# A change to a kernel

A Trainium2 kernel in raw Bass. Each change is traced through the code before it is run; then its result is given, and at the end why.

## The inputs

From the reference program:

~~~python
kernel_name = 'mk_adaln_ffn_d4_seqx_r8_0c1dc2'
~~~

The reference program's inputs, by name, type and shape:

~~~text
x: float32 [32, 32, 512]
itok_B_78_3631: int32 [32]
itok_Bx16_0_63: int32 [32, 16]
itok_B_207_1644: int32 [32]
itok_B_3_7: int32 [32]
itok_B_0_4: int32 [32]
L0_cond_log_dt: float32 [32]
L0_cond_C: float32 [32, 64, 2]
L0_cond_log_A_real: float32 [32, 64]
L0_cond_A_imag: float32 [32, 64]
L0_cond_D: float32 [32]
L0_ffn_Wg: float32 [1376, 512]
L0_ffn_Wu: float32 [1376, 512]
L0_ffn_Wd: float32 [512, 1376]
L0_ffn_ag: float32 [1376]
L0_ffn_au: float32 [1376]
L0_ffn_ad: float32 [512]
L1_cond_Wq: float32 [4096, 512]
L1_cond_Wk: float32 [1024, 512]
L1_cond_Wv: float32 [1024, 512]
L1_cond_Wo: float32 [512, 4096]
L1_cond_q_norm_w: float32 [128]
L1_cond_k_norm_w: float32 [128]
L1_cond_k_cache: float32 [64, 32, 8, 128]
L1_cond_v_cache: float32 [64, 32, 8, 128]
L1_ffn_gate_w: float32 [8, 512]
L1_ffn_gate_b: float32 [8]
L1_ffn_expert_w: float32 [8, 512, 512]
L1_ffn_expert_b: float32 [8, 512]
L2_cond_A: float32 [8, 512, 16]
L2_cond_B: float32 [8, 16, 512]
L2_ffn_W: float32 [512, 512]
L2_ffn_b: float32 [512]
L2_ffn_A: float32 [16, 16, 512]
L2_ffn_B: float32 [16, 512, 16]
L2_ffn_probs: float32 [16]
L3_cond_weight: float32 [512, 512]
L3_cond_lora_A: float32 [5, 512, 32]
L3_cond_lora_B_w: float32 [512, 32]
L3_ffn_w_gate: float32 [1376, 512]
L3_ffn_w_up: float32 [1376, 512]
L3_ffn_w_down: float32 [512, 1376]
~~~

## The kernel

This version passes the check below. Parts that the changes do not touch are left out, as marked.

~~~python
from contextlib import ExitStack
import numpy as np
import concourse.bass as bass
from concourse import mybir
F32 = mybir.dt.float32
F32R = mybir.dt.float32r
I32 = mybir.dt.int32
BF16 = mybir.dt.bfloat16
ALU = mybir.AluOpType
ACT = mybir.ActivationFunctionType
AX_X = mybir.AxisListType.X
P = 128
B, S, H = 32, 32, 512
TOK = B * S
HALF = TOK // 2
# ... lines 16 to 19 left out
LO_N, HI_N = 32, H // 32
D = 128
HQ, HK = 32, 8
REP = HQ // HK
PAGES, PSIZE, NPP = 64, 32, 16
CACHE = NPP * PSIZE
KEYS = CACHE + S
VCH = CACHE // P
GROUPS = (HQ + HK) // REP
TT = TOK // P
# ... lines 30 to 38 left out
ATT_SCALE = 1.0 / float(np.sqrt(D))
# ... lines 40 to 62 left out
def early(n, k):
    return isinstance(n, int) and n < k
def at(i, n=1):
    return bass.ds(i, n)
def f32(ap):
    return ap.bitcast(F32)
# ... lines 69 to 72 left out
    def sb(self, name, shape, dt=F32):
        return self.ctx.enter_context(self.nc.sbuf_tensor(name, shape, dt))
    def ps(self, name, shape):
        return self.ctx.enter_context(self.nc.psum_tensor(name, shape, F32))
    def sem(self, name):
        handle = self.ctx.enter_context(self.nc.semaphore(name))
        self.used.append(handle.num)
        return handle
def three_passes(nc, out, w_hi, w_lo, x_hi, x_lo, start, stop):
    nc.tensor.matmul(out, w_hi, x_hi, start=start, stop=False)
    nc.tensor.matmul(out, w_hi, x_lo, start=False, stop=False)
    return nc.tensor.matmul(out, w_lo, x_hi, start=False, stop=stop)
# ... lines 85 to 92 left out
        for part in (PI_1, PI_2, PI_3):
# ... lines 94 to 100 left out
def setup_phase(nc, d, g):
    with ExitStack() as ctx:
# ... lines 103 to 116 left out
        low = c.sb("s_low", [P, S, LO_N])
# ... lines 118 to 130 left out
        with nc.Block() as block:
            @block.sync
            def _(sp):
# ... lines 134 to 146 left out
                for n, src in enumerate(("L1_cond_q_norm_w", "L1_cond_k_norm_w")):
                    sp.dma_start(nw[:, n, :], d[src].rearrange("(a s) -> a s", a=1).to_broadcast([P, D])).then_inc(in_m, 16)
# ... lines 149 to 151 left out
                for q in range(NPP // VCH):
                    sp.dma_start(g["vpage"][q * PSIZE:(q + 1) * PSIZE, :], d["vpages"][q:q + 1, :].to_broadcast([PSIZE, B * VCH])).then_inc(in_m, 16)
# ... lines 154 to 291 left out
def conv_phase(nc, d, g, following):
    AHEAD = KT - 1
    SG = 4
# ... lines 295 to 297 left out
    with ExitStack() as ctx:
# ... lines 299 to 307 left out
        with nc.Block() as block:
# ... lines 309 to 320 left out
            def _(act):
                for t in range(steps):
                    act.wait_ge(masked, t + 1)
                    nc.scalar.activation(places(xh, t), y[t % 2][:].rearrange("p s m b -> p m s b"), ACT.Copy).then_inc(hi_done, 1)
# ... lines 325 to 329 left out
            def _(dve):
                mask = g["lmask"][:].rearrange("p (o m) b -> p o m b", o=1).to_broadcast([P, SG, KT, B])
                for t in range(steps):
# ... lines 333 to 335 left out
                    nc.vector.tensor_tensor(y[t % 2][:], acc[t % 2][:], mask, ALU.mult).then_inc(masked, 1)
                    dve.wait_ge(hi_done, t + 1)
                    nc.vector.tensor_tensor(places(xl, t), y[t % 2][:].rearrange("p s m b -> p m s b"), f32(places(xh, t)), ALU.subtract).then_inc(lo_done, 1)
# ... lines 339 to 356 left out
class WeightStream:
# ... lines 358 to 365 left out
        self.ahead = False
# ... lines 367 to 370 left out
    def high_part(self, act, t, u, i):
# ... lines 372 to 374 left out
        self.nc.scalar.activation(self.hi[u % 2], self.raw[u % 2], ACT.Copy).then_inc(self.w_hi, 1)
    def low_part(self, pool, t, u, i):
        pool.wait_ge(self.w_hi, t + 1)
        self.nc.gpsimd.tensor_tensor(self.lo[u % 2], self.raw[u % 2], f32(self.hi[u % 2]), ALU.subtract).then_inc(self.w_ready, 1)
    def to_ternary(self, dve, t, u, i):
# ... lines 380 to 383 left out
        for n, (above, below) in enumerate(self.thresholds):
# ... lines 385 to 390 left out
            self.nc.vector.scalar_tensor_tensor(self.hi[u % 2][:, cols], raw, above, sign, ALU.is_gt, ALU.subtract).then_inc(self.w_ready, 1)
# ... lines 392 to 399 left out
        self.ahead = True
# ... lines 401 to 409 left out
def gate_up_phase(nc, d, g, hh, hl, tag, w, func, gate_scale, up_scale, following, gate_room, vector_first=None, scalar_last=None):
# ... lines 411 to 413 left out
    with ExitStack() as ctx:
# ... lines 415 to 420 left out
        with nc.Block() as block:
# ... lines 422 to 426 left out
            def _(act):
                def gate(t, u, i):
# ... lines 429 to 431 left out
                    nc.scalar.activation(sg[u], acc[u][:, 0, :], func, scale=gate_scale(t)).then_inc(gated, 1)
                def step(t, u, i):
                    if not ternary:
# ... lines 435 to 438 left out
                        elif not isinstance(t, int):
# ... lines 440 to 455 left out
            def _(dve):
                def hidden(t, u, i):
# ... lines 458 to 463 left out
                    nc.vector.tensor_tensor(tl, hf, f32(th), ALU.subtract).then_inc(h_done, 1)
                    dve.wait_ge(h_done, 2 * t + 2)
                def step(t, u, i):
                    if ternary:
                        if early(t, 1):
                            if not w.ahead:
                                w.to_ternary(dve, 0, 0, 0)
                                w.to_ternary(dve, 1, 1, 0)
                        elif not isinstance(t, int):
# ... lines 473 to 488 left out
            def _(pe):
                def product(t, u, i):
# ... lines 491 to 493 left out
                    for n in range(2):
                        for k in range(KT):
                            cols = slice(n * W + k * P, n * W + (k + 1) * P)
                            for half in range(2):
                                out = acc[u][:, n, half * HALF:(half + 1) * HALF]
                                x_h, x_l = (m[:, k, half * HALF:(half + 1) * HALF] for m in (xh, xl))
# ... lines 500 to 502 left out
                                else:
                                    last = three_passes(nc, out, w.hi[u][:, cols], w.lo[u][:, cols], x_h, x_l, k == 0, k == KT - 1)
                    last.then_inc(w.used, 1)
                run_steps(pe, IT, 2, product)
def accumulate_phase(nc, d, g, tag, w, moving, finish, produce=None, load_extra=None, first=None, vector_first=None,
                     side=None, store=None, following=None, token_major=False):
    n_k, unroll, ternary = w.n_k, w.unroll, w.thresholds
    with ExitStack() as ctx:
# ... lines 511 to 515 left out
        low_on_gpsimd = [m for m in range(KT) if finish.low and finish.whole and m % 2]
        with nc.Block() as block:
            @block.sync
            def _(sp):
                def step(t, u, i):
                    if not (w.ahead and early(t, 2)):
# ... lines 522 to 533 left out
            def _(act):
# ... lines 535 to 538 left out
                if finish.high:
                    for m in range(KT):
# ... lines 541 to 544 left out
                        finish.high(m, acc[:, m, :]).then_inc(high_done, 1)
            @block.gpsimd
            def _(pool):
# ... lines 548 to 551 left out
                for m in low_on_gpsimd:
                    pool.wait_ge(high_done, m + 1)
                    finish.low(nc.gpsimd, m, acc[:, m, :]).then_inc(low_done_g, 1)
            @block.vector
            def _(dve):
# ... lines 557 to 573 left out
                def low(m):
                    if finish.low and m not in low_on_gpsimd:
                        dve.wait_ge(high_done, m + 1)
                        finish.low(nc.vector, m, acc[:, m, :]).then_inc(low_done, 1)
                for m in range(KT):
                    if finish.whole:
                        dve.wait_ge(sums, m + 1)
                        finish.whole(m, acc[:, m, :]).then_inc(whole_done, 1)
                        if m:
                            low(m - 1)
                    else:
                        low(m)
                if finish.whole:
                    low(KT - 1)
            @block.tensor
            def _(pe):
                if first:
                    first(pe, acc)
                def product(t, u, i):
# ... lines 593 to 595 left out
                    opens = isinstance(t, int) and t == 0 and not first
                    closes = isinstance(t, int) and t == n_k - 1
                    for m in range(KT):
                        cols = slice(m * P, (m + 1) * P)
                        for half in range(2):
                            out = acc[:, m, half * HALF:(half + 1) * HALF]
                            x_h, x_l = moving(t, u, i, 2 * m + half if token_major else half)
                            if token_major:
                                last = three_passes(nc, out, x_h, x_l, w.hi[u % 2], w.lo[u % 2], opens, closes)
# ... lines 605 to 607 left out
                            else:
                                last = three_passes(nc, out, w.hi[u % 2][:, cols], w.lo[u % 2][:, cols], x_h, x_l, opens, closes)
# ... lines 610 to 626 left out
class Finish:
    def __init__(self, whole=None, high=None, low=None):
        self.whole, self.high, self.low = whole, high, low
def onto_residual(nc, g, scalar, batch_major=True, split=True):
# ... lines 631 to 638 left out
    return Finish(whole=whole, high=lambda m, acc: nc.scalar.activation(xh[:, m, :], resid[:, m, :], ACT.Copy),
                  low=lambda eng, m, acc: eng.tensor_tensor(xl[:, m, :], resid[:, m, :], f32(xh[:, m, :]), ALU.subtract))
def resident(hi, lo):
    def moving(t, u, i, half):
        cols = slice(half * HALF, (half + 1) * HALF)
        if isinstance(t, int):
# ... lines 645 to 647 left out
def project_phase(nc, d, g, cache):
    xh, xl = g["xh"], g["xl"]
    W = REP * D
    V_GROUPS = HK // REP
# ... lines 652 to 655 left out
    with ExitStack() as ctx:
# ... lines 657 to 660 left out
        sq = c.sb("q_sq", [P, REP, D])
        ss, rt, rs = ([c.sb(f"q_{x}{n}", [P, REP]) for n in range(2)] for x in ("ss", "rt", "rs"))
        qn, qc, qs, qr = ([c.sb(f"q_{x}{n}", [P, REP, D]) for n in range(2)] for x in ("qn", "qc", "qs", "qr"))
        st = [c.sb(f"q_st{n}", [P, BPT, REP, S]) for n in range(2)]
        vs = [c.sb(f"q_vs{n}", [P, W]) for n in range(2)]
        eps = c.sb("q_eps", [P, 1])
        acc = [c.ps(f"q_acc{n}", [P, REP, D]) for n in range(ACC)]
        tp = [c.ps(f"q_tp{n}", [P, REP, P]) for n in range(2)]
# ... lines 669 to 678 left out
        def rotary_steps(eng, step):
            for slot in range(2):
                for tile in range(TT):
                    step(slot, slot, tile, slot * TT + tile, 0)
            with eng.Fori(1, HK // 2) as i:
                for slot in range(2):
                    for tile in range(TT):
                        step(i * 2 + slot, slot, tile, i * (2 * TT) + (slot * TT + tile), 0)
# ... lines 687 to 689 left out
        with nc.Block() as block:
            @block.sync
            def _(sp):
                def load(grp, slot):
                    sp.dma_start(raw[slot][:], d["w1_qkv"][at(grp)].rearrange("o p (k m) -> (o p) k m", k=KT)).then_inc(w_in[slot], 16)
                load(0, 0)
                load(1, 1)
                cache.load_keys(sp, 0, 0)
                def step(grp, slot, tile, n, table):
                    if tile == 1 and not (isinstance(grp, int) and grp + 2 >= n_groups):
                        sp.wait_ge(w_ready, (grp + 1) * KT)
                        load(grp + 2, slot)
# ... lines 702 to 713 left out
            def weight_piece(grp, tile):
                return tile - 1 if 1 <= tile <= KT and not (isinstance(grp, int) and grp + 1 >= n_groups) else None
            @block.gpsimd
            def _(pool):
                def low_part(grp, slot, k):
                    pool.wait_ge(w_hi, grp * KT + k + 1)
                    nc.gpsimd.tensor_tensor(wl[slot][:, k], raw[slot][:, k], f32(wh[slot][:, k]), ALU.subtract).then_inc(w_ready, 1)
                def step(grp, slot, tile, n, table):
# ... lines 722 to 725 left out
                    tab = g["rope_c"][:, table, tile, :].rearrange("p (o n) -> p o n", o=1).to_broadcast([P, REP, D])
                    nc.gpsimd.tensor_tensor(qc[u][:], qn[u][:], tab, ALU.mult).then_inc(cosed, 1)
                    k = weight_piece(grp, tile)
                    if k is not None:
                        low_part(grp + 1, 1 - slot, k)
                for k in range(KT):
                    low_part(0, 0, k)
                cache.take_rows(pool, 0, 0)
                for j in range(VCH):
                    cache.load_values(0, j)
# ... lines 736 to 739 left out
            def _(act):
                act.wait_ge(eps_set, 1)
                def high_part(grp, slot, k):
                    if k == 0:
                        act.wait_ge(w_in[slot], (grp - slot) * 8 + 16)
                        if not early(grp, 2):
                            act.wait_ge(done, (grp - 1) * TT)
                    nc.scalar.activation(wh[slot][:, k], raw[slot][:, k], ACT.Copy).then_inc(w_hi, 1)
                def evacuate(n, u):
# ... lines 749 to 751 left out
                    nc.scalar.activation(st[u][:].rearrange("p b r s -> p r b s"),
                                         tp[u][:].rearrange("p r (b s) -> p r b s", b=BPT), ACT.Copy).then_inc(staged, 1)
                def step(grp, slot, tile, n, table):
# ... lines 755 to 762 left out
                    if k is not None:
                        high_part(grp + 1, 1 - slot, k)
# ... lines 765 to 767 left out
                    nc.scalar.activation(rt[u][:], ss[u][:], ACT.Sqrt, bias=eps[:], scale=1.0 / D).then_inc(rooted, 1)
# ... lines 769 to 775 left out
                for n in range(NV):
# ... lines 777 to 779 left out
                    nc.scalar.activation(vs[n % 2][:], acc[n % ACC][:].rearrange("p r d -> p (r d)"), ACT.Copy).then_inc(v_staged, 1)
            @block.vector
            def _(dve):
                nc.vector.memset(eps[:], RMS_EPS).then_inc(eps_set, 1)
                hd = D // 2
# ... lines 785 to 802 left out
                def step(grp, slot, tile, n, table):
# ... lines 804 to 815 left out
                    nc.vector.tensor_tensor(qn[u][:], acc[tile % ACC][:], rs[u][:].rearrange("p (r o) -> p r o", o=1).to_broadcast([P, REP, D]),
# ... lines 817 to 820 left out
                    for half in range(2):
                        tab = g["rope_s"][:, table, tile, half * hd:(half + 1) * hd].rearrange("p (o n) -> p o n", o=1).to_broadcast([P, REP, hd])
# ... lines 823 to 827 left out
            def _(pe):
                pe.wait_ge(row_sums, 1)
                nc.tensor.matmul(p_tot[:, 0:3], ones[:], tot[:], start=True, stop=True).then_inc(totals, 1)
                def project(grp, slot, tile, n):
                    if tile == 0:
                        pe.wait_ge(w_ready, (grp + 1) * KT)
                    if not early(n, ACC):
                        if isinstance(n, int) and n >= NQ + ACC:
# ... lines 836 to 838 left out
                    for k in range(KT):
                        rows = slice(tile * P, (tile + 1) * P)
                        last = three_passes(nc, acc[tile % ACC][:].rearrange("p r d -> p (r d)"), xh[:, k, rows], xl[:, k, rows],
                                            wh[slot][:, k], wl[slot][:, k], k == 0, k == KT - 1)
                    last.then_inc(done, 1)
                def transpose(n, u):
# ... lines 845 to 847 left out
                    for r in range(REP):
                        last = nc.tensor.transpose(tp[u][:, r, :], qr[u][:, r, :], g["ident"][:])
                    last.then_inc(turned, 1)
                def step(grp, slot, tile, n, table):
                    project(grp, slot, tile, n)
# ... lines 853 to 859 left out
class CacheLoads:
    def __init__(self, nc, c, d, g):
        self.nc, self.d, self.g = nc, d, g
        self.keys = [c.sb("a_kb0", [P, NPP, HK, PSIZE])]
        self.values = [c.sb("a_vb0", [P, VCH, HK * D])]
        self.rows = [c.sb(f"a_vidx{n}", [P, VCH], I32) for n in range(2)]
        self.k_in, self.v_in = ([c.sem(f"att_{x}{n}") for n in range(2)] for x in ("k_in", "v_in"))
        self.rows_taken, self.gate = c.sem("att_rows_taken"), c.sem("att_gate_pool")
    def second_slot(self, c):
        self.keys.append(c.sb("a_kb1", [P, NPP, HK, PSIZE]))
        self.values.append(c.sb("a_vb1", [P, VCH, HK * D]))
    def load_keys(self, sp, b, s, slot_free=None):
        pages = self.nc.values_load_multi_w_load_instructions(
            self.g["bt"][0:1, bass.ds(b * NPP, NPP)], engines=[mybir.EngineType.SP], min_val=0, max_val=PAGES - 1,
            skip_runtime_bounds_check_because="the block table names pages of the cache")[1]
        if slot_free:
            slot_free()
        for j in range(NPP):
            sp.dma_start(self.keys[s][:, j].rearrange("p h k -> p (h k)"),
                         self.d["kT_pages"][bass.ds(pages[j], 1)].rearrange("o p f -> (o p) f")).then_inc(self.k_in[s], 16)
    def take_rows(self, pool, b, s):
        self.nc.gpsimd.tensor_copy(self.rows[s][:], self.g["vrow"][:, bass.ds(b * VCH, VCH)]).then_inc(self.rows_taken, 1)
        pool.wait_ge(self.rows_taken, b + 1)
        pool.sem_inc(self.gate, 1)
    def load_values(self, s, j):
        self.nc.gpsimd.indirect_dma_start(self.values[s][:, j, :], None, self.d["v_rows"],
                                          bass.IndirectOffsetOnAxis(ap=self.rows[s][:, j:j + 1], axis=0)).then_inc(self.v_in[s], 16)
def attention_phase(nc, d, g, cache):
    G = REP * S
    assert G == P
    with ExitStack() as ctx:
        c = Core(nc, ctx)
        cache.second_slot(c)
        kb, vb, k_in, v_in = cache.keys, cache.values, cache.k_in, cache.v_in
        qk = [c.sb(f"a_qk{n}", [P, GROUPS, G]) for n in range(2)]
        vn = [c.sb(f"a_vn{n}", [S, HK * D]) for n in range(2)]
        mask = [c.sb(f"a_mask{n}", [P, KEYS]) for n in range(2)]
# ... lines 897 to 904 stand in the diff
        tpm = [c.ps(f"a_tpm{n}", [P, VCH, G]) for n in range(2)]
        tpn = c.ps("a_tpn", [S, 2, G])
        oo = c.ps("a_oo", [P, 2, G])
        length_taken = c.sem("att_length_taken")
        qk_in, vn_in, stored = ([c.sem(f"att_{x}{n}") for n in range(2)] for x in ("qk_in", "vn_in", "stored"))
# ... lines 910 to 919 stand in the diff
            with eng.Fori(1, B // 2 - 1) as i:
                for u in range(TURN):
                    step(i * TURN + u, u, i, True)
# ... lines 923 to 928 stand in the diff
            return (n + by, u + by, i) if u + by < TURN else (n + by, u + by - TURN, i + 1)
        with nc.Block() as block:
            @block.sync
            def _(sp):
                def load(b, s):
                    if not early(b, 1):
                        cache.load_keys(sp, b, s, None if early(b, 2) else lambda: sp.wait_ge(mixed, (b - 1) * HK))
                    sp.dma_start(qk[s][:], g["qk_scr"][at(b)].rearrange("o p g r -> (o p) g r")).then_inc(qk_in[s], 16)
                    sp.dma_start(vn[s][:], g["v_scr"][bass.ds(b * S, S), :]).then_inc(vn_in[s], 16)
                def store(b, s):
                    sp.wait_ge(o_moved, (b + 1) * HK)
                    sp.dma_start(g["o_scr"][at(b)].rearrange("o p r -> (o p) r"), ob[s][:].rearrange("p h r -> p (h r)")).then_inc(stored[s], 16)
                load(0, 0)
                load(1, 1)
                with sp.Fori(1, B // 2) as i:
                    for s in range(2):
                        load(i * 2 + s, s)
                        store(i * 2 + (s - 2), s)
                for s in range(2):
                    store(B - 2 + s, s)
                    sp.wait_ge(stored[s], 16 * (B // 2))
            @block.gpsimd
            def _(pool):
# ... lines 952 to 997 stand in the diff
                        act.wait_ge(normed, n - 1)
                    v = u % 2
# ... lines 1000 to 1012 stand in the diff
                    dve.wait_ge(mixed, n + 1)
# ... lines 1014 to 1024 stand in the diff
                    dve.wait_ge(length_taken, b + 1)
                    if not early(b, 2):
# ... lines 1027 to 1037 stand in the diff
                    if h == 0:
                        dve.wait_ge(masked, i * 2 + s + 1)
                    dve.wait_ge(scored, n + 1)
# ... lines 1041 to 1081 stand in the diff
                    if not early(n, 2):
                        pe.wait_ge(moved_m, n - 1)
                        pe.wait_ge(moved_n, n - 1)
                    for j in range(VCH):
                        nc.tensor.transpose(tpm[v][:, j, :], pn[v][:, j * P:(j + 1) * P], g["ident"][:])
                    nc.tensor.transpose(tpn[:, v, :], pn[v][:, CACHE:KEYS], g["ident"][:]).then_inc(turned, 1)
                def mix(n, u, s, h, i):
                    v = u % 2
                    if h == 0:
                        pe.wait_ge(v_in[s], (i + 1) * (16 * VCH))
                        pe.wait_ge(vn_in[s], (i + 1) * 16)
                    pe.wait_ge(moved_m, n + 1)
                    pe.wait_ge(moved_n, n + 1)
# ... lines 1095 to 1107 stand in the diff
                    step(u, u, 0)
                with pe.Fori(1, B // 2) as i:
# ... lines 1110 to 1118 stand in the diff
        c = Core(nc, ctx)
        ring = [c.sb(f"wo_o{n}", [P, B, P]) for n in range(2)]
        mh, ml = ([c.sb(f"wo_{x}{n}", [P, TOK], F32R) for n in range(2)] for x in ("mh", "ml"))
        o_in = [c.sem(f"wo_o_in{n}") for n in range(2)]
        def load_extra(sp, t, u, i, made):
            if u % REP:
                return
            s = u // REP
            if not early(t, 2 * REP):
                sp.wait_ge(made, (t - REP) * 2)
            sp.dma_start(ring[s][:], g["o_scr"][:, :, bass.ds(t * S, P)].rearrange("b p r -> p b r")).then_inc(o_in[s], 16)
        def produce(dve, t, u, i, made):
            s, r = u // REP, u % REP
            if r == 0:
                dve.wait_ge(o_in[s], (i + 1) * 16)
            src = ring[s][:, :, r * S:(r + 1) * S]
            hi, lo = (m[u % 2][:].rearrange("p (b s) -> p b s", b=B) for m in (mh, ml))
            nc.vector.tensor_copy(hi, src).then_inc(made, 1)
            dve.wait_ge(made, t * 2 + 1)
            nc.vector.tensor_tensor(lo, src, f32(hi), ALU.subtract).then_inc(made, 1)
        def moving(t, u, i, tile):
            cols = slice(tile * P, (tile + 1) * P)
            return mh[u % 2][:, cols], ml[u % 2][:, cols]
        copied = Finish(high=lambda m, acc: nc.scalar.activation(xt[:, 2 * m:2 * m + 2, :].rearrange("p t f -> p (t f)"), acc, ACT.Copy))
        accumulate_phase(nc, d, g, "wo", w, moving, copied, produce=produce, load_extra=load_extra, token_major=True)
class LowRankWeights:
    PARTS = (("w2_b", KT * P), ("w3_la", KT * 2 * P), ("w3_wb", (KT + 2) * H))
    def __init__(self, nc, kept):
        self.hi = [kept.sb(f"lr_hi_{n}", [P, w], F32R) for n, w in self.PARTS]
        self.lo = [kept.sb(f"lr_lo_{n}", [P, w], F32R) for n, w in self.PARTS]
        self.fold_hi, self.fold_lo = kept.sb("lr_fold_hi", [P, H], F32R), kept.sb("lr_fold_lo", [P, H], F32R)
    def stage(self, c):
        self.a = c.sb("lr_a", [P, KT, P])
        self.fa = c.sb("lr_fa", [P, KT, 2 * P])
        self.wb = c.sb("lr_wb", [P, KT + 2, H])
        self.mixed = c.sb("lr_mixed", [P, 2, P])
# ... lines 1155 to 1165 left out
def route_phase(nc, d, g, xt, slot_of, tile_expert, x_slots, lr, probs, old_semaphores):
    E = EXPERTS
    with ExitStack() as ctx:
# ... lines 1169 to 1171 left out
        before, ones = c.sb("r_before", [P, P]), c.sb("r_ones", [P, P])
# ... lines 1173 to 1177 left out
        mx, taken, slot = (c.sb(f"r_{x}", [P, TT]) for x in ("mx", "taken", "slot"))
# ... lines 1179 to 1189 left out
        with nc.Block() as block:
# ... lines 1191 to 1203 left out
            def _(pe):
# ... lines 1205 to 1211 left out
                for half in range(2):
                    pe.wait_ge(x_even, 2 * half + 2)
                    pe.wait_ge(x_odd, 2 * half + 2)
                    cols = slice(half * HALF, (half + 1) * HALF)
# ... lines 1216 to 1234 left out
                for j in range(2):
                    last = nc.tensor.matmul(p_fold[:], lr.mixed[:, j, :], lr.wb[:, KT + j, :], start=False, stop=j == 1)
                last.then_inc(folding, 1)
            @block.vector
            def _(dve):
# ... lines 1240 to 1272 left out
                first = start[:, 0:E].rearrange("p (o e) -> p o e", o=1).to_broadcast([P, TT, E])
                chain(nc.vector.scalar_tensor_tensor(place[:], first, float(P), place[:], ALU.mult, ALU.add))
                tt(place[:], place[:], sel[:], ALU.mult)
                chain(nc.vector.reduce_sum(slot[:], place[:], AX_X))
                nc.vector.tensor_copy(slot_of[:], slot[:]).then_inc(placed, 1)
# ... lines 1278 to 1282 left out
                for j in range(2):
                    tsc(lr.mixed[:, j, :], p_fold[:, j * P:(j + 1) * P], probs[:, j:j + 1], None, ALU.mult, ALU.bypass)
                dve.sem_inc(weighted, 1)
                dve.wait_ge(fold_hi, 1)
                nc.vector.tensor_tensor(lr.fold_lo[:], p_fold[:], f32(lr.fold_hi[:]), ALU.subtract).then_inc(fold_lo, 1)
            @block.scalar
            def _(act):
                for t in range(0, TT, 2):
                    act.wait_ge(turned, t + 1)
                    nc.scalar.activation(x_t[:, :, t * P:(t + 1) * P], px[0][:], ACT.Copy).then_inc(x_even, 1)
                for half in range(2):
                    cols = slice(half * HALF, (half + 1) * HALF)
                    act.wait_ge(products, half + 1)
                    nc.scalar.activation(z_t[:, cols], pz_t[:, cols], ACT.Copy).then_inc(moved, 1)
                for n in range(len(lr.PARTS)):
                    act.wait_ge(lr.part_in[n], 16)
                    nc.scalar.activation(lr.hi[n][:], lr.raw[n][:], ACT.Copy).then_inc(part_hi, 1)
                act.wait_ge(folding, 1)
                nc.scalar.activation(lr.fold_hi[:], p_fold[:], ACT.Copy).then_inc(fold_hi, 1)
            @block.gpsimd
            def _(pool):
# ... lines 1304 to 1308 left out
                for n in range(len(lr.PARTS)):
                    pool.wait_ge(part_hi, n + 1)
                    nc.gpsimd.tensor_tensor(lr.lo[n][:], lr.raw[n][:], f32(lr.hi[n][:]), ALU.subtract).then_inc(part_lo, 1)
def expert_phase(nc, d, g, slots, tile_expert, x_slots, y_slots):
    W = KT * H
    PIECES = [slice(h * W // 2, (h + 1) * W // 2) for h in range(2)]
    CUT = W // 8
    with ExitStack() as ctx:
# ... lines 1317 to 1322 left out
        xh, xl = ([part[n].rearrange("p (k s) -> p k s", k=KT) for n in range(2)] for part in (slots.hi, slots.lo))
        px = [c.ps(f"e_px{n}", [P, KT, P]) for n in range(2)]
        py = [c.ps(f"e_py{n}", [P, H]) for n in range(2)]
# ... lines 1326 to 1333 left out
        with nc.Block() as block:
# ... lines 1335 to 1352 left out
            def _(act):
                def high_parts(t, u, i):
                    for h, piece in enumerate(PIECES):
# ... lines 1356 to 1358 left out
                        nc.scalar.activation(wh[u][:, piece], raw[u][:, piece], ACT.Copy).then_inc(w_hi, 1)
                    act.wait_ge(turned, t + 1)
                    nc.scalar.activation(xh[u], px[u][:], ACT.Copy).then_inc(x_hi, 1)
                run_steps(act, SLOT_TILES, 2, high_parts)
            @block.gpsimd
            def _(pool):
                def low_part(t, u, i):
                    for h, piece in enumerate(PIECES):
                        cols = slice(piece.start, piece.start + CUT)
                        pool.wait_ge(w_hi, t * 2 + (h + 1))
                        nc.gpsimd.tensor_tensor(wl[u][:, cols], raw[u][:, cols], f32(wh[u][:, cols]), ALU.subtract).then_inc(w_lo_g, 1)
# ... lines 1370 to 1378 left out
            def _(dve):
# ... lines 1380 to 1388 left out
                def step(t, u, i):
                    for h, piece in enumerate(PIECES):
                        cols = slice(piece.start + CUT, piece.stop)
                        dve.wait_ge(w_hi, t * 2 + (h + 1))
                        nc.vector.tensor_tensor(wl[u][:, cols], raw[u][:, cols], f32(wh[u][:, cols]), ALU.subtract).then_inc(w_lo, 1)
                    dve.wait_ge(x_hi, t + 1)
                    nc.vector.tensor_tensor(xl[u], px[u][:], f32(xh[u]), ALU.subtract).then_inc(x_lo, 1)
# ... lines 1396 to 1400 left out
            def _(pe):
                def product(t, u):
# ... lines 1403 to 1405 left out
                    for k in range(KT):
                        cols = slice(k * H, (k + 1) * H)
# ... lines 1408 to 1410 left out
                        last = three_passes(nc, py[u][:], xh[u][:, k, :], xl[u][:, k, :], wh[u][:, cols], wl[u][:, cols], k == 0, k == KT - 1)
# ... lines 1412 to 1424 left out
def collect_phase(nc, g, slot_of, y_slots):
    resid, xh, xl = g["resid"], g["xh"], g["xl"]
    with ExitStack() as ctx:
# ... lines 1428 to 1432 left out
        def low_part(eng, t):
            cols = slice(t * P, (t + 1) * P)
            return eng.tensor_tensor(xl[:, :, cols], resid[:, :, cols], f32(xh[:, :, cols]), ALU.subtract)
        with nc.Block() as block:
# ... lines 1437 to 1453 left out
            def _(dve):
                for t in range(TT):
                    cols = slice(t * P, (t + 1) * P)
# ... lines 1457 to 1462 left out
            def _(act):
                for t in range(TT):
                    cols = slice(t * P, (t + 1) * P)
                    act.wait_ge(added, t + 1)
                    nc.scalar.activation(xh[:, :, cols], resid[:, :, cols], ACT.Copy).then_inc(x_hi, 1)
def low_rank_phase(nc, d, g, lr, bias, following):
    xh, xl, resid = g["xh"], g["xl"], g["resid"]
    (b_hi, b_lo), (a_hi, a_lo), (w_hi, w_lo) = (lr.parts(n) for n in range(3))
    halves = [slice(n * HALF, (n + 1) * HALF) for n in range(2)]
    LAST = (2, 3, 0, 1)
    with ExitStack() as ctx:
# ... lines 1474 to 1481 left out
        with nc.Block() as block:
# ... lines 1483 to 1486 left out
            def _(pe):
                for cols in halves:
                    for k in range(KT):
                        last = three_passes(nc, acc[:, 0, cols], b_hi[:, k, :], b_lo[:, k, :], xh[:, k, cols], xl[:, k, cols], k == 0, k == KT - 1)
                    last.then_inc(down_sums, 1)
                for n, cols in enumerate(halves):
                    pe.wait_ge(down_lo, n + 1)
                    for m in range(KT):
                        rows = slice(m * P, (m + 1) * P)
                        three_passes(nc, acc[:, m, cols], lr.fold_hi[:, rows], lr.fold_lo[:, rows], lh[:, 0, cols], ll[:, 0, cols],
                                     True, True).then_inc(up_sums, 1)
                for n, cols in enumerate(halves):
                    for j in range(2):
                        for k in range(KT):
                            pe.wait_ge(x_lo_odd if k % 2 else x_lo_even, n * 2 + k // 2 + 1)
                            last = three_passes(nc, acc[:, j, cols], a_hi[:, k, j * P:(j + 1) * P], a_lo[:, k, j * P:(j + 1) * P],
                                                xh[:, k, cols], xl[:, k, cols], k == 0, k == KT - 1)
                        last.then_inc(low_sums, 1)
                for m in LAST:
                    rows = slice(m * P, (m + 1) * P)
                    for n, cols in enumerate(halves):
                        if m < 2:
                            pe.wait_ge(low_masked, n * 2 + m + 1)
                        for k in range(KT):
                            three_passes(nc, acc[:, m, cols], w_hi[:, k, rows], w_lo[:, k, rows], xh[:, k, cols], xl[:, k, cols], k == 0, False)
                pe.wait_ge(low_lo, 4)
                for m in LAST:
                    rows = slice(m * P, (m + 1) * P)
                    for cols in halves:
                        for j in range(2):
                            last = three_passes(nc, acc[:, m, cols], w_hi[:, KT + j, rows], w_lo[:, KT + j, rows], lh[:, j, cols], ll[:, j, cols], False, j == 1)
                        last.then_inc(out_sums, 1)
            @block.vector
            def _(dve):
                def masked(j, cols, mask, n):
                    mk = mask[:, n * B // 2:(n + 1) * B // 2].rearrange("p (b o) -> p b o", o=1).to_broadcast([P, B // 2, S])
                    return nc.vector.tensor_tensor(hf[:, j, cols].rearrange("p (b s) -> p b s", s=S), acc[:, j, cols].rearrange("p (b s) -> p b s", s=S), mk, ALU.mult)
                for n, cols in enumerate(halves):
# ... lines 1525 to 1527 left out
                    nc.vector.tensor_tensor(ll[:, 0, cols], hf[:, 0, cols], f32(lh[:, 0, cols]), ALU.subtract).then_inc(down_lo, 1)
                for n, cols in enumerate(halves):
                    def x_low(m):
                        dve.wait_ge(x_hi, n * KT + m + 1)
                        nc.vector.tensor_tensor(xl[:, m, cols], resid[:, m, cols], f32(xh[:, m, cols]), ALU.subtract).then_inc(x_lo_even, 1)
# ... lines 1533 to 1537 left out
                for n, cols in enumerate(halves):
                    for j in range(2):
# ... lines 1540 to 1542 left out
                        nc.vector.tensor_tensor(ll[:, j, cols], hf[:, j, cols], f32(lh[:, j, cols]), ALU.subtract).then_inc(low_lo, 1)
                following.ahead_ternary(dve)
                for n in range(2 * KT):
                    m, cols = LAST[n // 2], halves[n % 2]
                    dve.wait_ge(out_hi, n + 1)
                    nc.vector.tensor_tensor(xl[:, m, cols], acc[:, m, cols], f32(xh[:, m, cols]), ALU.subtract).then_inc(out_lo, 1)
            @block.scalar
            def _(act):
                for n, cols in enumerate(halves):
                    act.wait_ge(down_masked, n + 1)
                    nc.scalar.activation(lh[:, 0, cols], hf[:, 0, cols], ACT.Copy).then_inc(down_hi, 1)
                for n, cols in enumerate(halves):
                    for m in range(KT):
                        act.wait_ge(added, n * KT + m + 1)
                        nc.scalar.activation(xh[:, m, cols], resid[:, m, cols], ACT.Copy).then_inc(x_hi, 1)
                for n, cols in enumerate(halves):
                    for j in range(2):
                        act.wait_ge(low_masked, n * 2 + j + 1)
                        nc.scalar.activation(lh[:, j, cols], hf[:, j, cols], ACT.Copy).then_inc(low_hi, 1)
                for n in range(2 * KT):
                    m, cols = LAST[n // 2], halves[n % 2]
                    act.wait_ge(out_sums, n + 1)
                    nc.scalar.activation(xh[:, m, cols], acc[:, m, cols], ACT.Copy).then_inc(out_hi, 1)
            @block.gpsimd
            def _(pool):
                for n, cols in enumerate(halves):
                    for m in (1, 3):
                        pool.wait_ge(x_hi, n * KT + m + 1)
                        nc.gpsimd.tensor_tensor(xl[:, m, cols], resid[:, m, cols], f32(xh[:, m, cols]), ALU.subtract).then_inc(x_lo_odd, 1)
def program(nc, d, out, upto=99):
    Core.used.clear()
    with ExitStack() as ctx:
# ... lines 1575 to 1642 left out
        if upto > 1:
            cache = CacheLoads(nc, ca, d, g)
# ... lines 1645 to 1680 left out
    both = np.stack([tiles_of(w.T, KT, IT * P) for w in (wg, wu)])
# ... lines 1682 to 1686 left out
def layouts(i):
# ... lines 1688 to 1717 left out
    low = np.concatenate([i["L3_cond_lora_B_w"].T] * LABELS)
# ... lines 1719 to 1751 left out
~~~

## The check

Each version is built for the chip and then run in the instruction-level simulator with its race detector on. The run must end, and the outputs must be finite and agree with the reference within bounds. A version can fail by a data race, a semaphore race, a deadlock, NaN or inf, wrong values, a read of memory that it has not written, or a refusal by the build. The simulator fills memory that was never written with NaN and refuses most reads of bytes that still belong to an earlier tile. The race detector takes semaphore waits and drains, with what follows from them, as order. Queue order serves between TensorE's matmuls and transposes, except in the row-tile case below; on another engine it does not order a compute instruction's write after an earlier compute instruction's read, whatever the distance. It also counts as data races, when nothing orders them, two engines on one PSUM bank and 32-partition quadrant, reads included; two matmuls from different row tiles of one tiling mode into one bank and quadrant; and two Pool instructions in which different Q7 cores both read or both write the same 16 partitions, the cores being counted from each operand's start partition. A wait on an engine's compute instruction covers its earlier compute instructions. Most reads of SBUF or PSUM bytes last written under another tensor's name are refused, padding included.

## Change 1, to the kernel above

~~~diff
--- before.py
+++ after.py
@@ -897,8 +897,8 @@
         length = [c.sb(f"a_length{n}", [P, 1]) for n in range(2)]
         ob = [c.sb(f"a_ob{n}", [P, HK, G]) for n in range(2)]
         sm, pr, pn = ([c.sb(f"a_{x}{n}", [P, KEYS]) for n in range(2)] for x in ("sm", "pr", "pn"))
-        ptm, ptn = [c.sb(f"a_ptm{n}", [P, VCH, G]) for n in range(2)], [c.sb(f"a_ptn{n}", [S, G]) for n in range(2)]
-        kh, kl = ([c.sb(f"a_k{x}{n}", [P, NPP, PSIZE], F32R) for n in range(2)] for x in ("h", "l"))
+        ptm, ptn = [c.sb(f"a_ptm{n}", [P, VCH, G]) for n in range(4)], [c.sb(f"a_ptn{n}", [S, G]) for n in range(4)]
+        kh, kl = ([c.sb(f"a_k{x}{n}", [P, KEYS], F32R) for n in range(2)] for x in ("h", "l"))
         qh, ql = ([c.sb(f"a_q{x}{n}", [P, G], F32R) for n in range(2)] for x in ("h", "l"))
         mx, den, rc = (c.sb(f"a_{x}", [P, 2]) for x in ("mx", "den", "rc"))
         sc = [c.ps(f"a_sc{n}", [P, 1024]) for n in range(2)]
@@ -910,10 +910,11 @@
         o_moved, gate_dve = c.sem("att_o_moved"), c.sem("att_gate_dve")
         masked, scored, shifted, exped, inverse, normed, turned, moved_m, moved_n, mixed = (
             c.sem(f"att_{n}") for n in ("masked", "scored", "shifted", "exped", "inverse", "normed", "turned", "moved_m", "moved_n", "mixed"))
+        small_high, small_low = c.sem("att_small_high"), c.sem("att_small_low")
         high, low, low_g = (c.sem(f"att_{n}") for n in ("high", "low", "low_gpsimd"))
         NU = B * HK
         TURN = 2 * HK
-        TOP = NPP // 4
+        TOP = NPP // 2
         def unit_steps(eng, step):
             for u in range(TURN):
                 step(u, u, 0, True)
@@ -923,6 +924,10 @@
             last = B // 2 - 1
             for u in range(TURN):
                 step(last * TURN + u, u, last, u < TURN - 2)
+        def pages(part, first, last):
+            return part[:, first * PSIZE:last * PSIZE].rearrange("p (j k) -> p j k", k=PSIZE)
+        FRONT = HALF - CACHE // 2
+        SCORES = slice(FRONT, FRONT + KEYS)
         def final(n):
             return isinstance(n, int) and n == NU - 1
         def ahead(n, u, i, by):
@@ -952,46 +957,45 @@
                 def low_keys(n, u, i):
                     v, slot, h = u % 2, u // HK, u % HK
                     pool.wait_ge(high, n + 1)
-                    nc.gpsimd.tensor_tensor(kl[v][:, 0:TOP], kb[slot][:, 0:TOP, h, :], f32(kh[v][:, 0:TOP]), ALU.subtract).then_inc(low_g, 1)
+                    nc.gpsimd.tensor_tensor(pages(kl[v], 0, TOP), kb[slot][:, 0:TOP, h, :], f32(pages(kh[v], 0, TOP)), ALU.subtract).then_inc(low_g, 1)
                 def step(n, u, i, more):
                     v, h, s = u % 2, u % HK, u // HK
-                    if h == 2 and not early(n, HK) and not (isinstance(n, int) and n >= NU - HK):
+                    if h == 3 and not early(n, HK) and not (isinstance(n, int) and n >= NU - HK):
                         if u < HK:
                             pool.wait_ge(mixed, i * TURN)
                             cache.take_rows(pool, i * 2 + 1, 1)
                         else:
                             pool.wait_ge(mixed, i * TURN + HK)
                             cache.take_rows(pool, i * 2 + 2, 0)
-                    if not final(n):
-                        low_keys(*ahead(n, u, i, 1))
                     pool.wait_ge(inverse, n + 1)
                     if not early(n, 2):
                         pool.wait_ge(turned, n - 1)
                     pool.sem_inc(cache.gate, 1)
                     nc.gpsimd.tensor_scalar(pn[v][:], pr[v][:], rc[:, v:v + 1], 1.0, ALU.mult, ALU.mult).then_inc(normed, 1)
-                    if 2 <= h < 2 + VCH and not early(n, HK) and not (isinstance(n, int) and n >= NU - HK):
-                        cache.load_values(1 - s, h - 2)
-                low_keys(0, 0, 0)
+                    if 3 <= h < 3 + VCH and not early(n, HK) and not (isinstance(n, int) and n >= NU - HK):
+                        cache.load_values(1 - s, h - 3)
+                    if more:
+                        low_keys(*ahead(n, u, i, 2))
+                for n in range(2):
+                    low_keys(n, n, 0)
                 cache.take_rows(pool, 1, 1)
                 for j in range(VCH):
                     cache.load_values(1, j)
                 unit_steps(pool, step)
             @block.scalar
             def _(act):
-                def move_main(n, u):
+                def move_main(n, q):
                     act.wait_ge(turned, n + 1)
-                    if not early(n, 2):
-                        act.wait_ge(mixed, n - 1)
-                    nc.scalar.activation(ptm[u][:], tpm[u][:], ACT.Copy).then_inc(moved_m, 1)
+                    if not early(n, 4):
+                        act.wait_ge(mixed, n - 3)
+                    nc.scalar.activation(ptm[q][:], tpm[q % 2][:], ACT.Copy).then_inc(moved_m, 1)
                 def high_parts(n, u, i):
                     v, slot, h = u % 2, u // HK, u % HK
                     if h == 0:
                         act.wait_ge(k_in[slot], (i + 1) * (16 * NPP))
-                        act.wait_ge(qk_in[slot], (i + 1) * 16)
                     if not early(n, 2):
                         act.wait_ge(scored, n - 1)
-                    nc.scalar.activation(qh[v][:], qk[slot][:, h, :], ACT.Copy)
-                    nc.scalar.activation(kh[v][:], kb[slot][:, :, h, :], ACT.Copy).then_inc(high, 1)
+                    nc.scalar.activation(pages(kh[v], 0, NPP), kb[slot][:, :, h, :], ACT.Copy).then_inc(high, 1)
                 def step(n, u, i, more):
                     act.wait_ge(shifted, n + 1)
                     if not early(n, 2):
@@ -1000,13 +1004,13 @@
                     nc.scalar.activation(pr[v][:], sm[v][:], ACT.Exp, bias=mx[:, v:v + 1], scale=-1.0,
                                          accum_out=den[:, v:v + 1]).then_inc(exped, 1)
                     if not early(n, 1):
-                        move_main(n - 1, 1 - v)
+                        move_main(n - 1, (u - 1) % 4)
                     if more:
                         high_parts(*ahead(n, u, i, 2))
                 for n in range(2):
                     high_parts(n, n, 0)
                 unit_steps(act, step)
-                move_main(NU - 1, 1)
+                move_main(NU - 1, (NU - 1) % 4)
             @block.vector
             def _(dve):
                 def move_out(n, v, s, h):
@@ -1014,11 +1018,11 @@
                     if h == 0 and not early(n, 2 * HK):
                         dve.wait_ge(stored[s], (n - s * HK))
                     nc.vector.tensor_copy(ob[s][:, h, :], oo[:, v, :]).then_inc(o_moved, 1)
-                def move_new(n, v):
+                def move_new(n, q):
                     dve.wait_ge(turned, n + 1)
-                    if not early(n, 2):
-                        dve.wait_ge(mixed, n - 1)
-                    nc.vector.tensor_copy(ptn[v][:], tpn[:, v, :]).then_inc(moved_n, 1)
+                    if not early(n, 4):
+                        dve.wait_ge(mixed, n - 3)
+                    nc.vector.tensor_copy(ptn[q][:], tpn[:, q % 2, :]).then_inc(moved_n, 1)
                 def take_length(b, s):
                     nc.vector.tensor_copy(length[s][:], g["lens"][:, 1, at(b)]).then_inc(length_taken, 1)
                 def make_mask(b, s):
@@ -1027,11 +1031,24 @@
                         dve.wait_ge(shifted, (b - 1) * HK)
                     dve.sem_inc(gate_dve, 1)
                     nc.vector.tensor_scalar(mask[s][:], g["keyidx"][:], length[s][:], NEG, ALU.is_ge, ALU.mult).then_inc(masked, 1)
-                def low_parts(n, u, i):
+                def low_keys(n, u, i):
                     v, slot, h = u % 2, u // HK, u % HK
                     dve.wait_ge(high, n + 1)
-                    nc.vector.tensor_tensor(ql[v][:], qk[slot][:, h, :], f32(qh[v][:]), ALU.subtract)
-                    nc.vector.tensor_tensor(kl[v][:, TOP:], kb[slot][:, TOP:, h, :], f32(kh[v][:, TOP:]), ALU.subtract).then_inc(low, 1)
+                    nc.vector.tensor_tensor(pages(kl[v], TOP, NPP), kb[slot][:, TOP:, h, :], f32(pages(kh[v], TOP, NPP)), ALU.subtract).then_inc(low, 1)
+                def queries_and_new(n, u, i):
+                    h, slot = u % HK, u // HK
+                    return u % 2, qk[slot][:, h, :], qk[slot][:, HK + h // REP, (h % REP) * S:(h % REP + 1) * S]
+                def small_highs(n, u, i):
+                    v, queries, new = queries_and_new(n, u, i)
+                    if u % HK == 0:
+                        dve.wait_ge(qk_in[u // HK], (i + 1) * 16)
+                    nc.vector.tensor_copy(qh[v][:], queries)
+                    nc.vector.tensor_copy(kh[v][:, CACHE:KEYS], new).then_inc(small_high, 1)
+                def small_lows(n, u, i):
+                    v, queries, new = queries_and_new(n, u, i)
+                    dve.wait_ge(small_high, n + 1)
+                    nc.vector.tensor_tensor(ql[v][:], queries, f32(qh[v][:]), ALU.subtract)
+                    nc.vector.tensor_tensor(kl[v][:, CACHE:KEYS], new, f32(kh[v][:, CACHE:KEYS]), ALU.subtract).then_inc(small_low, 1)
                 def step(n, u, i, more):
                     v, s, h = u % 2, u // HK, u % HK
                     next_batch = not (isinstance(n, int) and n >= NU - HK)
@@ -1041,41 +1058,49 @@
                     if not early(n, 2):
                         dve.wait_ge(exped, n - 1)
                     dve.sem_inc(gate_dve, 1)
-                    nc.vector.tensor_tensor_reduce(out=sm[v][:], in0=sc[v][:, 0:KEYS], in1=mask[s][:], scale=-ATT_SCALE, scalar=3e38,
+                    nc.vector.tensor_tensor_reduce(out=sm[v][:], in0=sc[v][:, SCORES], in1=mask[s][:], scale=-ATT_SCALE, scalar=3e38,
                                                    op0=ALU.add, op1=ALU.min, accum_out=mx[:, v:v + 1]).then_inc(shifted, 1)
                     if not final(n):
-                        low_parts(*ahead(n, u, i, 1))
+                        low_keys(*ahead(n, u, i, 1))
                     dve.wait_ge(exped, n + 1)
                     if not early(n, 2):
                         dve.wait_ge(normed, n - 1)
                     nc.vector.reciprocal(rc[:, v:v + 1], den[:, v:v + 1]).then_inc(inverse, 1)
-                    if not early(n, 2):
-                        w = u - 2 if u >= 2 else u + 2 * HK - 2
-                        move_out(n - 2, v, w // HK, w % HK)
+                    if more:
+                        small_highs(*ahead(n, u, i, 2))
+                    if not early(n, 3):
+                        w = (u - 3) % TURN
+                        move_out(n - 3, w % 2, w // HK, w % HK)
                     if not early(n, 1):
-                        move_new(n - 1, 1 - v)
+                        move_new(n - 1, (u - 1) % 4)
+                    if more:
+                        small_lows(*ahead(n, u, i, 2))
                     if next_batch and h == 4:
                         take_length(i * 2 + (s + 1), 1 - s)
                     if next_batch and h == 5:
                         make_mask(i * 2 + (s + 1), 1 - s)
                 take_length(0, 0)
                 make_mask(0, 0)
-                low_parts(0, 0, 0)
+                for n in range(2):
+                    small_highs(n, n, 0)
+                    small_lows(n, n, 0)
+                low_keys(0, 0, 0)
                 unit_steps(dve, step)
-                move_out(NU - 2, 0, 1, HK - 2)
-                move_new(NU - 1, 1)
-                move_out(NU - 1, 1, 1, HK - 1)
+                move_new(NU - 1, (NU - 1) % 4)
+                for u in range(TURN - 3, TURN):
+                    move_out(NU - TURN + u, u % 2, 1, u % HK)
             @block.tensor
             def _(pe):
                 def score(n, u, s, h, i):
                     v = u % 2
                     pe.wait_ge(low, n + 1)
+                    pe.wait_ge(small_low, n + 1)
                     pe.wait_ge(low_g, n + 1)
                     if not early(n, 2):
                         pe.wait_ge(shifted, n - 1)
-                    new = qk[s][:, HK + h // REP, (h % REP) * S:(h % REP + 1) * S]
-                    three_passes(nc, sc[v][:, 0:CACHE].rearrange("p (j k) -> p j k", k=PSIZE), qh[v][:], ql[v][:], kh[v][:], kl[v][:], True, True)
-                    nc.tensor.matmul(sc[v][:, CACHE:KEYS], qk[s][:, h, :], new, start=True, stop=True).then_inc(scored, 1)
+                    for keys in (slice(0, HALF - FRONT), slice(HALF - FRONT, KEYS)):
+                        last = three_passes(nc, sc[v][:, FRONT + keys.start:FRONT + keys.stop], qh[v][:], ql[v][:], kh[v][:, keys], kl[v][:, keys], True, True)
+                    last.then_inc(scored, 1)
                 def turn(n, u):
                     v = u % 2
                     pe.wait_ge(normed, n + 1)
@@ -1095,13 +1120,13 @@
                     if not early(n, 2):
                         pe.wait_ge(o_moved, n - 1)
                     for j in range(VCH):
-                        nc.tensor.matmul(oo[:, v, :], vb[s][:, j, h * D:(h + 1) * D], ptm[v][:, j, :], start=j == 0, stop=False)
-                    nc.tensor.matmul(oo[:, v, :], vn[s][:, h * D:(h + 1) * D], ptn[v][:], start=False, stop=True).then_inc(mixed, 1)
+                        nc.tensor.matmul(oo[:, v, :], vb[s][:, j, h * D:(h + 1) * D], ptm[u % 4][:, j, :], start=j == 0, stop=False)
+                    nc.tensor.matmul(oo[:, v, :], vn[s][:, h * D:(h + 1) * D], ptn[u % 4][:], start=False, stop=True).then_inc(mixed, 1)
                 def step(u, n, i):
                     score(n, u, u // HK, u % HK, i)
-                    if not early(n, 2):
-                        w = u - 2 if u >= 2 else u + 2 * HK - 2
-                        mix(n - 2, w, w // HK, w % HK, i if u >= 2 else i - 1)
+                    if not early(n, 3):
+                        w = (u - 3) % TURN
+                        mix(n - 3, w, w // HK, w % HK, i if u >= 3 else i - 1)
                     if not early(n, 1):
                         turn(n - 1, u + 1)
                 for u in range(2 * HK):
@@ -1110,9 +1135,9 @@
                     for u in range(2 * HK):
                         step(u, i * (2 * HK) + u, i)
                 last = B // 2 - 1
-                mix(NU - 2, 2 * HK - 2, 1, HK - 2, last)
                 turn(NU - 1, 1)
-                mix(NU - 1, 2 * HK - 1, 1, HK - 1, last)
+                for u in range(TURN - 3, TURN):
+                    mix(NU - TURN + u, u, 1, u % HK, last)
 def output_projection(nc, d, g, w, xt):
     assert H == HALF
     with ExitStack() as ctx:
~~~

### Trace

1. The diff, in order.
 - Allocation: `ptm` and `ptn` grow from 2 to 4 slots, and `kh`/`kl` become `[P, KEYS]` (544 columns).
 - New semaphores `small_high` and `small_low`; `TOP` goes from 4 to 8.
 - Helpers `pages`, `FRONT`, `SCORES`.
 - Pool: `take_rows` and `load_values` start at h 3, and `low_keys` runs two units ahead.
 - Scalar: queries leave `high_parts`, and `move_main` takes slot n % 4.
 - Vector: `small_highs`/`small_lows` are added, `move_out` lags 3 units instead of 2, and `move_new` uses 4 slots.
 - Tensor: scores take three passes over two slices, and `mix` lags 3 units instead of 2.
 - Tails are changed to match.

2. Score placement. HALF is 512 and CACHE is 512, so FRONT = 256 and SCORES = 256..800. The slices are keys 0..256 into columns 256..512 and keys 256..544 into columns 512..800. A PSUM bank holds 512 fp32, so each matmul stays in one bank. Each slice opens with its own start in its own bank, so neither clears the other's bits. `sc` is 4 KiB per slot, two banks. The vector reads exactly the written columns.

3. Who writes the new operands? For unit n, `kh[v][:, 0:512]` comes from scalar and `kh[v][:, 512:544]` from vector. `kl` columns 0..256 come from Pool, 256..512 from vector `low_keys`, 512..544 from `small_lows`. `score` waits low, small_low and low_g at n+1. Are the matmul reads all covered? Yes: `small_low` also covers `ql`, the earlier instruction on vector, and the high parts were waited on by the low writers. `small_lows` itself waits `small_high`, which covers the `qh` copy ahead of it.

4. Overwrites of those slots. Vector step n writes `small_highs(n+2)` after its `scored, n+1`, so score(n), the last reader of that parity, is done. Scalar `high_parts(n+2)` waits `scored` n+1 too. Pool `low_keys(n+2)` waits `high` n+3, which follows it. No overlap here. The qk reload waits `mixed` for the old batch, and that follows every score and hence every small low part.

5. Progress. PE step 0 needs units 0's low parts, all in the prologues. PE step 2 needs low 3 (vector step 1), small_low 3 (vector step 0) and low_g 3 (Pool step 0). Vector step 0 needs exped 1 from scalar step 0, which needs only shifted 1. Pool at n = 19 waits `mixed` 16; unit 15 is mixed in PE step 18, which needs low_g 19, issued in Pool step 16. At the tail, units 253 to 255 are mixed and moved out after the last turn. PE can mix 255 after `o_moved` 254, and move_out 253 needs only mixed 254. No cycle appears.

6. Four `ptm`/`ptn` slots. `move_main(n)` waits `mixed` n-3, so unit n-4 has been used. mix of w reads slot w % 4, and (u-3) % 16 keeps n % 4 across trips, 16 being a multiple of 4. `i - 1` for u < 3 gives w = 13..15, where h is not 0, so the i-dependent waits are not used. Slots agree.

7. Banks shared by two parities. `tpm` is `[P, 4, 128]`, 2 KiB, one full bank per slot. `tpn` is one `[S, 2, G]` tensor, 1 KiB per partition: both parities lie in one bank, quadrant 0. `oo` is `[P, 2, G]`, also 1 KiB and one bank for both parities. The four two-bank-or-larger groups add to sc 4, tpm 2, tpn 1, oo 1 = 8 banks. The Trainium skill's PSUM page says that two engines on one bank and quadrant collide even at disjoint columns. The question is then what keeps PE off `tpn[:, 1-v]` while vector reads `tpn[:, v]`.

8. Before the change, PE step 2 ran score(2), mix(0), turn(1). mix(0) had `pe.wait_ge(moved_n, n + 1)`, thus moved_n 1, so move_new(0) was finished before turn(1) wrote. After it, step 2 runs score(2), no mix (`early(n, 3)`), turn(1). turn(1) waits `normed` 2 only, since `early(1, 2)` skips `moved_n`.
 - normed 2 comes from Pool after inverse 2. Vector step 1 issues reciprocal(1), then small_highs(3), then `move_new(0, 0)`, which reads `tpn[:, 0, :]`.
 - inverse 2 fires ahead of move_new(0), so it does not cover it.
 - score(2) waits low 3 (vector step 1, earlier still), small_low 3 (vector step 0) and shifted 1.
 Nothing orders move_new(0) against the write of `tpn[:, 1, :]` by turn(1). In the other direction, move_new(0) waits only turned 1, which turn(0) gives.

9. Middle trip, n = 20. PE step 21: score(21) waits low 22 from vector step 20, before the reciprocal. mix(18) waits moved_n 19, moved_m 19 and o_moved 17. turn(20) waits normed 21 and moved_n 19. move_new(19), which makes moved_n 20, runs late in vector step 20. It is again unordered with turn(20). The gap repeats on every unit.

10. Same test on `oo`. Formerly mix(n) waited moved_n n+1, and vector issued move_out(n-1) just ahead of move_new(n), which covered it. Now move_out(n-1) is in vector step n+2 and move_new(n) in step n+1. Take mix(1), in PE step 4: it waits moved_n 2 (vector step 2), and score(4) waits low 5, issued in vector step 3 before `move_out(0, ...)`. `o_moved` is skipped for n = 1. turn(2), just before in PE step 3, waits normed 3, from inverse 3 of vector step 2. So move_out(0) reads `oo[:, 0, :]` while mix(1) may write `oo[:, 1, :]` in the same bank and quadrants. A second conflict of the same kind.

11. Other risks. New SBUF is 4 KiB for `ptm`, 1 KiB for `ptn` and 512 bytes for `kh`/`kl` per partition; the total cannot be formed. New semaphores have vector as sole incrementer, so no count is ambiguous.

12. Weighing. The arithmetic, slots and progress hold up. Dropping one unit of lag removed the `moved_n` wait that had implicitly kept PE out of the `tpn` and `oo` banks. The missing order is structural, so a detector going by waits should report it, first at turn(1) against move_new(0). The forecast is a data race by PSUM bank conflict.

Verdict before the run: it fails with a data race (chance of passing: 4 in 100).

### Result

The version failed with a data race.

~~~text
PsumBankConflict: PSUM bank conflict (core 0): PE WRITE(a_tpn) and the earlier DVE READ(a_tpn) both use PSUM bank 6, partitions 0-31, and nothing orders them: the earlier instruction is DVE instruction #718 and engine PE is only synchronized with DVE instructions through #715.
Prior Instruction I-6242 : DVE TensorCopy wait:S[att_turned]>=1 out=[dt.float32@a_ptn0_set:[[128, 32], [1, 128]]] in=[dt.float32@a_tpn_set:[[256, 32], [1, 128]]]  update:S[att_moved_n]++1
Current Instruction I-7276 :  PE Matmult out=[dt.float32@a_tpn_set+128:[[256, 32], [1, 128]]] in=[dt.float32@ident_sb_set:[[128, 128], [1, 128]], dt.float32@a_pn1_set+512:[[544, 128], [1, 32]]] start_tensor_calc=True stop_tensor_calc=True is_transpose=True tile_size=(128, 32) tile_position=(0, 0)  update:S[att_turned]++1
~~~

## Trying a fix

Step 8 found this: DVE instruction #718 is move_new(0) reading `a_tpn`, PE's matmul into `a_tpn_set+128` is turn(1), and #715 is as far as PE's waits reach. Step 10's `oo` gap is the same slip, so both need consecutive-unit waits.

~~~diff
--- before.py
+++ after.py
@@ -1107,5 +1107,6 @@
                     if not early(n, 2):
                         pe.wait_ge(moved_m, n - 1)
-                        pe.wait_ge(moved_n, n - 1)
+                    if not early(n, 1):
+                        pe.wait_ge(moved_n, n)
                     for j in range(VCH):
                         nc.tensor.transpose(tpm[v][:, j, :], pn[v][:, j * P:(j + 1) * P], g["ident"][:])
@@ -1118,6 +1119,6 @@
                     pe.wait_ge(moved_m, n + 1)
                     pe.wait_ge(moved_n, n + 1)
-                    if not early(n, 2):
-                        pe.wait_ge(o_moved, n - 1)
+                    if not early(n, 1):
+                        pe.wait_ge(o_moved, n)
                     for j in range(VCH):
                         nc.tensor.matmul(oo[:, v, :], vb[s][:, j, h * D:(h + 1) * D], ptm[u % 4][:, j, :], start=j == 0, stop=False)
~~~

turn(n) now follows move_new(n-1), and mix(n) follows move_out(n-1), so neither shared bank is written during a read. The new risk is deadlock: move_new(n-1) needs turn(n-1), move_out(n-1) needs mix(n-1), and both vector steps come before the PE step that waits. The tail alternates mix and move_out safely. Space and counts stay unchanged. A race hidden later in the left-out lines remains possible, but passing is likely. Chance of passing: 88 in 100.

The patched version passed the check.

The patch cures the fault: the check passes with the four-slot buffers and the longer lag kept. The two hunks ran only together, and not on a chip, so the `oo` hunk is not proven alone. Given up is the overlap of `turn(n)` with `move_new(n-1)` and of `mix(n)` with `move_out(n-1)`. For `tpn`, calling `move_new` before the reciprocal could also supply the order, through `normed`; that was not run.

## Why change 1 failed

The rule that decides is in the check and in the Trainium skill's PSUM page: two engines may not touch one bank and quadrant at once, even at disjoint columns. Before the change, the `moved_n` wait of the mix that ran just ahead of each turn protected `tpn`, and the same wait covered the `move_out` issued before `move_new` for `oo`. On a chip the harm comes when the accesses overlap: `PSUM_COLLISION`, and mostly wrong data for the reader.

The trace in hindsight. The forecast was right, and step 8 decided it.

Step 7 is false in "four two-bank-or-larger groups": `sc` takes 4 banks and `tpm` 2, but `tpn` and `oo` take 1 each; the sum of 8 stands.

Step 12 is false in "Dropping one unit of lag removed the `moved_n` wait": the mix lag grew from 2 units to 3, and the wait is still in `mix`. Ahead of `turn(n)` it now reaches only `move_new(n-2)`, and in `mix(n)` it no longer covers `move_out(n-1)`, which is now issued after `move_new(n)`.

The second fault, in step 10, holds in the code but no run reported it. The patched version closes it along with the first. That version ran to its end with only stricter waits and the same allocations, which bears out step 5 on progress and settles that the space left open in step 11 suffices.

To carry over. When a software pipeline's lag changes, check for each PSUM bank and quadrant that two engines use, two slots of one tile included, which wait kept their accesses apart, and whether that wait still covers the earlier access after the move.
